# A change to a kernel

A Trainium2 kernel in raw Bass. Each change is traced through the code before it is run; then its result is given, and at the end why.

## The kernel

This version passes the check below. Parts that the changes do not touch are left out, as marked.

~~~python
from contextlib import ExitStack
import concourse.bass as bass
from concourse import mybir
F32 = mybir.dt.float32
BF16 = mybir.dt.bfloat16
U32 = mybir.dt.uint32
ALU = mybir.AluOpType
ACT = mybir.ActivationFunctionType
AX = mybir.AxisListType
ENGINE = mybir.EngineType
EVERY_ENGINE = [ENGINE.PE, ENGINE.Activation, ENGINE.Pool, ENGINE.DVE, ENGINE.SP]
P = 128
CT = 4
CW = CT * P
EPS = 1e-5
MASKED = -1.0e30
EXP_IS_ZERO = 104.0
PARTS = ("mamba", "moe0", "linear", "moe1", "decay", "deep", "window", "ffn3")
class Core:
    def __init__(self, nc, ctx, t):
        self.nc, self.ctx, self.t = nc, ctx, t
        self.N = t["x"].shape[0]
        self.T = self.N // P
        self.C = self.T // CT
        self.E = t["moe0_gate_w"].shape[1]
        self.L = 0
        self.bank = [ctx.enter_context(nc.psum_tensor(f"bank{i}", [P, 512], F32)) for i in range(8)]
        self.X = self.sb("X", [P, self.T, P])
        self.xnT = self.sb("xnT", [P, self.N])
        self.Q = 0
        self.sweeps = [range(0, CT), range(CT, self.T)]
        self.stats = self.sb("stats", [P, self.T, 6])
        self.meanvar = self.sb("meanvar", [P, self.T, 2])
        self.veps = self.sb("veps", [P, self.T])
        self.rstd = self.sb("rstd", [P, self.T])
        self.xn = self.sb("xn", [P, 2, CT, P])
# ... lines 37 to 39 left out
        self.mhalf = self.sb("mhalf", [P, 32])
# ... lines 41 to 43 left out
        self.ln_st = self.sem("ln_st")
        self.ln_mv = self.sem("ln_mv")
        self.ln_ve = self.sem("ln_ve")
        self.ln_rs = self.sem("ln_rs")
        self.ln_xn = self.sem("ln_xn")
        self.ln_tr = self.sem("ln_tr")
        self.ln_ev = self.sem("ln_ev")
        ROWS = (self.E * self.T + self.E) * P
# ... lines 52 to 56 left out
        self.step = self.sb("step", [P, max(self.T, self.E + 2 * self.T)])
# ... lines 58 to 66 left out
    def fill(self, sp):
        sp.wait_ge(self.made_blank, 1)
        E, REGION = self.E, self.REGION
        for n in ("moe0", "moe1"):
            for e in range(E):
                rows = self.slots[n][e * REGION:(e + 1) * REGION].rearrange("(b p) r -> p b r", p=P)
                sp.dma_start(rows, self.blank[:, e, None, :].to_broadcast([P, REGION // P, self.ROW])).then_inc(self.filled, 16)
            rows = self.slots[n][E * REGION:].rearrange("(b p) r -> p b r", p=P)
            sp.dma_start(rows, self.blank[:, E:2 * E, :]).then_inc(self.filled, 16)
    def sb(self, name, shape, dt=F32, ctx=None):
        return (ctx or self.ctx).enter_context(self.nc.sbuf_tensor(name, shape, dt))
    def sem(self, name):
        handle = self.nc.alloc_semaphore(name=name)
        self.part_sems.append(handle)
        return handle
    def end_part(self):
        self.nc.clear_and_free_semaphores(self.part_sems)
        self.nc.all_engine_barrier()
        self.part_sems = []
# ... lines 86 to 123 stand in the diff
        behind = 0 if bank is not None else 1
        if L > behind:
            pe.wait_ge(self.ln_ev, L - behind)
        dst = self.norm_bank(L) if bank is None else bank
        for i in range(CT):
            last = pe.transpose(dst[:, i * P:(i + 1) * P], self.xn[:, L % 2, i, :] if kept is None else kept[:, i, 0:P],
                                self.ident[:])
        last.then_inc(self.ln_tr, 1)
    def norm_bank(self, L):
        return self.bank[6 + L % 2]
    def norm_scalar(self, L, dst):
        self.nc.scalar.wait_ge(self.ln_tr, L + 1)
        self.nc.scalar.activation(dst, self.norm_bank(L)[:], ACT.Copy).then_inc(self.ln_ev, 1)
    def end_norm(self):
        self.L += self.C
        self.Q += len(self.sweeps)
def mamba(k):
    nc, t, N, C, T = k.nc, k.t, k.N, k.C, k.T
# ... lines 142 to 144 left out
    R = t["dt_proj_w"].shape[0]
# ... lines 146 to 148 left out
    BC = 2 * NS
    assert H == 2 and BC == 32 and R <= 32
    bank = k.bank
# ... lines 152 to 158 left out
    with tmp:
# ... lines 160 to 169 left out
        A = sb("A", [P, H, NS])
# ... lines 171 to 195 left out
        c_zero, c_id, c_more, c_warm = (k.sem("c_" + n) for n in ("zeroed", "ident", "more", "warm"))
        m_z, m_sel, m_xp = k.sem("m_zeroed"), k.sem("m_sel"), k.sem("m_xp4")
        s_st, s_mv, s_ve, s_rs, s_xn, s_tr, s_tev, s_xo = (
            k.sem("m_" + n) for n in ("stats", "meanvar", "veps", "rstd", "xn", "turned", "xT", "xo"))
        s_cw, s_tw, s_in, s_xc, s_z, s_zev = (k.sem("m_" + n) for n in ("taps_spread", "taps_w", "taps", "xc", "z", "sz"))
# ... lines 201 to 208 left out
        with nc.Block() as block:
# ... lines 210 to 234 left out
            def _(pool):
# ... lines 236 to 241 left out
                g.affine_select(out=k.ident[:], in_=k.ident[:], compare_op=ALU.not_equal, fill=1.0, base=0,
                                pattern=[[-1, P]], channel_multiplier=1).then_inc(c_id, 1)
# ... lines 244 to 452 left out
                def take_turned(c):
                    act.wait_ge(s_tr, c + 1)
                    nc.scalar.activation(xpad[:, PAD + c * CW:PAD + (c + 1) * CW], bank[7][:], ACT.Identity, bias=b1[:],
                                         scale=g1[:]).then_inc(s_tev, 1)
# ... lines 457 to 536 left out
            def _(sp):
                k.fill(sp)
            @block.tensor
            def _(pe):
                def spread(u):
                    c, n = divmod(u, NS)
                    wait(pe, q_dBx, u)
                    nc.tensor.matmul(b_bank[:], sel[:, n, :], BC3[:, cols(c)], start=True, stop=True).then_inc(q_b, 1)
                    wait(pe, q_cs, u)
                    if n == 4:
                        wait(pe, o_x1, c)
                    nc.tensor.matmul(c_bank[:], sel[:, NS + n, :], BC3[:, cols(c)], start=True, stop=True)\
                        .then_inc(q_c, 1)
# ... lines 550 to 630 left out
                def take_turned(c):
                    act.wait_ge(f_tr, c + 1)
                    nc.scalar.activation(k.xnT[:, cols(c)], b_bank[:], ACT.Identity, bias=b2[:], scale=g2[:])\
                        .then_inc(f_tev, 1)
# ... lines 635 to 755 left out
        last = nc.vector.max(top[:, i, :], src[:, i, :])
# ... lines 757 to 759 left out
        last = nc.vector.max_index(ti[:, i, :], top[:, i, :], src[:, i, :])
# ... lines 761 to 763 left out
def experts(k, name, gated):
    nc, t, C, T, E = k.nc, k.t, k.C, k.T, k.E
    L0, bank, pre = k.L, k.bank, name
# ... lines 767 to 769 left out
    NT = 2 * T + E - 1
# ... lines 771 to 774 left out
    sem = lambda n: k.sem(f"{name}_{n}")
# ... lines 776 to 795 left out
        place = [sb(f"place{j}", [P, T, E]) for j in range(2)]
        slotf = sb("slotf", [P, 2, T])
        slot = sb("slot", [P, 2 * T], U32)
        over, tiles, ends = sb("over", [P, E, T]), sb("tiles", [P, E]), sb("ends", [P, E])
        past, used = sb("past", [P, NT, E]), sb("used", [P, NT, E])
        who, gone, left, base = (sb(n, [P, NT]) for n in ("who", "gone", "left", "base"))
# ... lines 802 to 827 left out
            def _(sp):
                for dst, src in gates:
                    sp.dma_start(dst, src).then_inc(g_w, 16)
                for dst, src in weights:
                    sp.dma_start(dst, src).then_inc(s_w, 16)
# ... lines 833 to 845 left out
            def _(act):
                for c in range(C):
                    k.norm_scalar(L0 + c, k.xnT[:, c * CW:(c + 1) * CW])
                    tiles = slice(c * CT, (c + 1) * CT)
                    nc.scalar.activation(rows[1][:, tiles, 0:P], rows[0][:, tiles, 0:P], ACT.Copy).then_inc(s_same, 1)
                act.wait_ge(s_v, 2)
                nc.scalar.activation(ex[:], den[:], ACT.Exp).then_inc(g_ex, 1)
# ... lines 853 to 893 left out
                def step(ins):
                    nonlocal n
                    n += 1
                    ins.then_inc(s_v, 1)
                    dve.wait_ge(s_v, n)
# ... lines 899 to 1011 left out
            def _(pool):
                for i in range(NT):
                    pool.wait_ge(s_yw, i + 1)
                    index = xg[:, i % NB, P:P + 1].bitcast(U32)
                    nc.gpsimd.indirect_dma_start(answers, bass.IndirectOffsetOnAxis(index, 0), yw[:, i % NY, :], None)\
                        .then_inc(s_out[i % NY], 16)
# ... lines 1018 to 1124 left out
    nc, t, C, T = k.nc, k.t, k.C, k.T
    L0, bank = k.L, k.bank
# ... lines 1127 to 1129 left out
    sem = lambda n: k.sem("lin_" + n)
# ... lines 1131 to 1142 left out
        lw, s_g, s_p, s_v, s_m, s_h = (sem(n) for n in ("w", "g", "pow", "v", "m", "half"))
# ... lines 1144 to 1147 left out
            def _(sp):
                with nc.allow_non_contiguous_dma(reason="small weights"):
                    for dst, src in ((wqk[:, 0:P], t["lin_wqT"]), (wqk[:, P:2 * P], t["lin_wkT"]), (wv[:], t["lin_wv"]),
                                     (bqk[:, 0:P], t["lin_bq"].rearrange("(o d) -> o d", o=1)),
                                     (bqk[:, P:2 * P], t["lin_bk"].rearrange("(o d) -> o d", o=1)),
                                     (bv[:], t["lin_bv"].rearrange("(d o) -> d o", o=1)),
                                     (gam[:], t["lin_gamma"].partition_broadcast(P))):
                        sp.dma_start(dst, src).then_inc(lw, 16)
            @block.gpsimd
            def _(pool):
                nc.gpsimd.memset(half[:], -0.5).then_inc(s_h, 1)
                k.norm_pool()
                pool.wait_ge(s_h, 1)
                pool.wait_ge(s_v, 2)
                nc.gpsimd.tensor_tensor(nk[:], nk[:], half[:], ALU.pow).then_inc(s_p, 1)
            @block.scalar
            def _(act):
                for c in range(C):
                    k.norm_scalar(L0 + c, k.xnT[:, c * CW:(c + 1) * CW])
                act.wait_ge(s_T, 1)
                nc.scalar.activation(TQ[:], bank[0][:, 0:P], ACT.Copy).then_inc(s_TQ, 1)
# ... lines 1169 to 1249 left out
            def _(pe):
                for c in range(C):
                    if c >= 2:
                        pe.wait_ge(s_x, c - 1)
                    for i in range(CT):
                        dst = bank[c % 2][:, i * P:(i + 1) * P]
                        a = (c * CT + i) * P
                        nc.tensor.matmul(dst, k.xnT[:, a:a + P], M[:], start=True, stop=False)
                        last = nc.tensor.matmul(dst, k.ones[0:1, :], rrow[:], start=False, stop=True)
                    last.then_inc(s_o, 1)
            @block.vector
            def _(dve):
                for c in range(C):
                    dve.wait_ge(s_o, c + 1)
                    xt = k.X[:, c * CT:(c + 1) * CT, :]
                    nc.vector.tensor_tensor(xt, bank[c % 2][:].rearrange("p (i d) -> p i d", i=CT), xt, ALU.add)\
                        .then_inc(s_x, 1)
def deep(k):
    nc, t, C, T, E = k.nc, k.t, k.C, k.T, k.E
    L0, bank = k.L, k.bank
    RING, PROBS, COMB, START = 12, 8, 11, 12
    PARTS3 = 3 * E
    IND = 32
    tmp = ExitStack()
    sb = lambda n, shape, dt=F32: k.sb("deep_" + n, shape, dt, tmp)
    sem = lambda n: k.sem("deep_" + n)
    units = E * C
    with tmp:
# ... lines 1278 to 1296 left out
        s_z, s_sel = sem("zero"), sem("sel")
# ... lines 1298 to 1310 left out
        with nc.Block() as block:
            @block.sync
            def _(sp):
                with nc.allow_non_contiguous_dma(reason="small weights"):
                    for done, loads in ((g_w, ((gw[:], t["deep_gate_w"]),
                                               (gb[:], t["deep_gate_b"].rearrange("(e o) -> e o", o=1)))),
                                        (w_1, ((w1[:], mat("deep_w1")), (c1[:], col("deep_b1")))),
                                        (w_2, ((w2[:], mat("deep_w2")), (c2[:], col("deep_b2")))),
                                        (w_3, ((w3[:], mat("deep_w3")), (c3[:], col("deep_b3"))))):
                        for dst, src in loads:
                            sp.dma_start(dst, src).then_inc(done, 16)
            @block.gpsimd
            def _(pool):
                g = nc.gpsimd
                k.norm_pool()
                g.memset(sel[:], 0.0).then_inc(s_sel, 1)
                g.memset(v3[:], 0.0)
                g.memset(both[:], 0.0).then_inc(s_z, 1)
                for part in range(3):
                    pool.wait_ge(s_sel, part + 1)
                    g.affine_select(out=sel[:], in_=sel[:], compare_op=ALU.not_equal, fill=1.0, base=-E * part,
                                    pattern=[[-1, E], [0, P]], channel_multiplier=1).then_inc(s_sel, 1)
# ... lines 1333 to 1378 left out
                def spread(q):
                    e, c = divmod(q, C)
                    if q == 0:
                        pe.wait_ge(s_sel, 4)
                        pe.wait_ge(s_cte, 2)
                    wait(pe, s_pd, q - 1)
                    nc.tensor.matmul(bank[6 + q % 2][:], sel[:, e, :],
                                     bothT[0:PARTS3, c * CT:(c + 1) * CT, :].rearrange("p i q -> p (i q)"),
                                     start=True, stop=True).then_inc(s_sp, 1)
# ... lines 1388 to 1415 left out
                def take_turned(c):
                    act.wait_ge(k.ln_tr, L0 + c + 1)
                    nc.scalar.activation(k.xnT[:, c * CW:(c + 1) * CW], bank[7][:], ACT.Copy).then_inc(k.ln_ev, 1)
# ... lines 1419 to 1466 left out
            def _(dve):
# ... lines 1468 to 1481 left out
                def step(ins):
                    nonlocal n
                    n += 1
                    ins.then_inc(s_cb, 1)
                    dve.wait_ge(s_cb, n)
                wide = lambda a: a[:, :, None].to_broadcast([P, T, E])
# ... lines 1488 to 1519 left out
                def vstep(ins):
                    nonlocal m
                    m += 1
                    ins.then_inc(s_vs, 1)
                    dve.wait_ge(s_vs, m)
                dve.wait_ge(s_v, units)
                at = lambda a: v3[:, IND + a * E:IND + (a + 1) * E]
# ... lines 1527 to 1539 left out
def softmax_mixer(k, name, windowed):
    nc, t, C, T = k.nc, k.t, k.C, k.T
    bank = k.bank
    HEADS, HD = 16, P // 16
    G = HEADS // 2
    R, RV = 5, 7
    SLOTS = 8
    CONST = 6
    WINDOW = 64
    SCALE = float(HD) ** -0.5
    BW = WINDOW if windowed else P
# ... lines 1551 to 1553 left out
    sem = lambda n: k.sem(f"{name}_{n}")
    with tmp:
        wqkv = sb("wqkv", [P, 3 * P])
        bqkv = None if windowed else sb("bqkv", [P, 3 * P])
        wo = sb("wo", [P, P])
        bo = None if windowed else sb("bo", [P, P])
        MW = HW if windowed else P
        maskf = sb("maskf", [P, 2, MW])
        q_mask = sb("q_mask", [P, 2, MW], BF16)
        k_mask = sb("k_mask", [P, 2, MW], BF16)
        place = None if windowed else sb("place", [P, 2])
# ... lines 1565 to 1569 left out
        qp = [sb(f"qp{i}", [P, HEADS, SLOTS, HD], BF16) for i in range(2)]
        kp = [sb(f"kp{i}", [P, HEADS, SLOTS, HD], BF16) for i in range(2)]
        mp = sb("mp", [P, HEADS, SLOTS, HD], BF16)
        mx = sb("mx", [P, HEADS])
        mleft = sb("mleft", [P, 2, HEADS])
        V = sb("V", [P, RV, HEADS, 32])
        kT = sb("kT", [P, R, G, 2, P], BF16)
# ... lines 1577 to 1583 left out
        square = None if windowed else sb("square", [P, 2, HEADS, HD])
        norm2 = None if windowed else sb("norm2", [P, 2 * HEADS])
        norm2max = None if windowed else sb("norm2max", [P, 2 * HEADS])
        X0 = None if windowed else sb("X0", [P, T, P])
        bf16_bank = lambda b: bank[b][:].bitcast(BF16)
# ... lines 1589 to 1594 stand in the diff
            sem(n) for n in ("s", "mx", "mp", "mt", "q2", "t", "ex", "pv"))
        s_osb, s_t4, s_rec, s_on, s_t1, s_onT, s_pr, s_x, s_nm = (
            sem(n) for n in ("osb", "to_q", "rec", "on", "to_d", "onT", "proj", "x", "norm2"))
        loads = []
        if windowed:
# ... lines 1600 to 1700 stand in the diff
                                               k.identb[:])
                last.then_inc(done, 1)
            def turn_q(pe, y):
                wait(pe, s_raw, min(y + 2, T))
                turn(pe, y, qp, 6, s_tq)
# ... lines 1706 to 1708 left out
            def turn_maxima(pe, y):
                pe.wait_ge(s_mp, 5 * y + 5)
                pe.wait_ge(s_kT, 2 * min(y + 3, T))
                for g in range(G):
                    last = nc.tensor.transpose(bf16_bank(5)[:, g * P:(g + 1) * P],
                                               mp[:, 2 * g:2 * g + 2].rearrange("p h s d -> p (h s d)"), k.identb[:])
                last.then_inc(s_mt, 1)
            def masked(out, mask):
                dst = out[:, 0:2 * HW].rearrange("p (j q) -> p j q", j=2)[:, :, HW - MW:HW]
# ... lines 1718 to 1723 stand in the diff
                out = bank[g % 2]
                masked(out, q_mask)
                both = out[:, 0:2 * HW].rearrange("p (j q) -> p j q", j=2)
                for s, (a, b) in enumerate(((0, BW), (BW, HW))):
                    last = nc.tensor.matmul(both[:, :, a:b], qT[:, y % 3, g, :], kT[:, (y - 1 + s) % R, g, :, P - (b - a):P],
                                            start=False, stop=(s == 1), skip_group_check=True)
# ... lines 1730 to 1735 stand in the diff
                masked(out, k_mask)
                for j in range(2):
                    for s, (a, b) in enumerate(((0, BW), (BW, HW))):
                        last = nc.tensor.matmul(out[:, j * HW + a:j * HW + b], kT[:, (y - 1 + s) % R, g, j, :],
# ... lines 1740 to 1742 left out
            def values(pe, y, m):
# ... lines 1744 to 1746 left out
                pe.wait_ge(s_ex, y * G + 2 * m + 2)
# ... lines 1748 to 1764 left out
            def project(pe, y):
                pe.wait_ge(s_onT, y + 1)
# ... lines 1767 to 1774 stand in the diff
                        if inside(y + 2):
# ... lines 1776 to 1778 left out
                        if w == 1 and before:
# ... lines 1780 to 1790 left out
                        if w == 6 and inside(y + 5):
                            qkv(pe, y + 5)
                        if w == 7 and before:
                            project(pe, y - 1)
            def take_raw(act, y):
                act.wait_ge(s_qkv, y + 1)
# ... lines 1797 to 1802 stand in the diff
                    act.wait_ge(s_raw, y + 1)
# ... lines 1804 to 1806 left out
                wide = lambda a: a[:, :, None, :].to_broadcast([P, HEADS, 3, HD])
                nc.scalar.activation(qp[y % 2][:, :, 2:5, :], wide(qk[:, 0]), ACT.Copy)
# ... lines 1809 to 1814 stand in the diff
                act.wait_ge(s_tq, y + 1)
                wait(act, s_s, G * (y - 2))
# ... lines 1817 to 1822 stand in the diff
                nc.scalar.activation(kT[rows, y % R, :, u, :], bf16_bank(5)[rows, :].rearrange("p (g q) -> p g q", g=G),
                                     ACT.Copy).then_inc(s_kT, 1)
            def weights(act, y, w):
                n = y * G + w
# ... lines 1827 to 1835 stand in the diff
                        if w == 0 and inside(y + 4):
# ... lines 1837 to 1842 left out
                            take_qT(act, y + 3)
# ... lines 1844 to 1849 stand in the diff
                wait(dve, s_sp, 4 * (y - 2) + 1)
                nc.vector.tensor_tensor(raw[:, y % 2, :], bank[6][:, 0:3 * P], bqkv[:], ALU.add).then_inc(s_raw, 1)
            def maximum(dve, y, g):
                dve.wait_ge(s_s, y * G + (g + 1))
                if g == 0:
                    wait(dve, s_mp, 5 * y)
                nc.vector.tensor_reduce(mx[:, 2 * g:2 * g + 2], bank[g % 2][:, 0:2 * HW].rearrange("p (j q) -> p j q", j=2),
# ... lines 1857 to 1862 stand in the diff
                v.tensor_reduce(norm2[:], square[:].rearrange("p a h d -> p (a h) d"), AX.X, ALU.add).then_inc(s_nm, 1)
# ... lines 1864 to 1869 stand in the diff
                v = nc.vector
                v.tensor_copy(at(0), mx[:]).then_inc(s_mp, 1)
                dve.wait_ge(s_mp, 5 * y + 1)
                v.tensor_tensor(mleft[:, 0], mx[:], at(0), ALU.subtract).then_inc(s_mp, 1)
                dve.wait_ge(s_mp, 5 * y + 2)
                v.tensor_copy(at(1), mleft[:, 0]).then_inc(s_mp, 1)
                dve.wait_ge(s_mp, 5 * y + 3)
                v.tensor_tensor(mleft[:, 1], mleft[:, 0], at(1), ALU.subtract).then_inc(s_mp, 1)
                dve.wait_ge(s_mp, 5 * y + 4)
                v.tensor_copy(at(2), mleft[:, 1]).then_inc(s_mp, 1)
            def maxima_onto_q(dve, y):
                dve.wait_ge(s_mt, y + 1)
                wait(dve, s_t, G * (y - 1))
# ... lines 1883 to 1888 left out
            def normalise(dve, y):
# ... lines 1890 to 1892 left out
                nc.vector.reciprocal(rec[:], cols[:, :, HD]).then_inc(s_rec, 1)
# ... lines 1894 to 1899 left out
                nc.vector.tensor_copy(onT[:], bank[7][:, 0:P]).then_inc(s_onT, 1)
# ... lines 1901 to 1911 stand in the diff
                        if w == 1 and before:
                            take_values(dve, y - 1)
                        if w == 3 and before:
# ... lines 1915 to 1927 left out
            def rotate(pool, y):
# ... lines 1929 to 1937 left out
                nc.gpsimd.tensor_tensor(to[:, 0], rot[:, 0], rot[:, 1], ALU.subtract)
                nc.gpsimd.tensor_tensor(to[:, 1], rot[:, 2], rot[:, 3], ALU.add).then_inc(s_rot, 1)
# ... lines 1940 to 1950 stand in the diff
            small, both = sb("small", [P, 2]), sb("both", [1, 4])
            s_f = sem("flag")
            with nc.Block() as block:
# ... lines 1954 to 1968 left out
                def _(pe):
                    pe.wait_ge(s_f, 1)
                    for a in range(2):
                        last = nc.tensor.matmul(bank[0][0:1, a * P:(a + 1) * P], small[:, a:a + 1], k.ident[:],
                                                start=True, stop=True)
                    last.then_inc(s_f, 1)
# ... lines 1975 to 1977 left out
            with nc.If(band_is_enough == 0):
                nc.all_engine_barrier()
                all_keys(k, name, dict(wqkv=wqkv, bqkv=bqkv, wo=wo, qk=raw[:, 0, 0:2 * P], left=left, qp=qp[0], kp=kp[0],
                                       mp=mp, mx=mx, mleft=mleft, V=V[:, 0], ks=kT[:, 0, :, 0, :], qs=qT[:, 0],
                                       q2=q2[:, 0], osb=osb, rec=rec, on=on, onT=onT, X0=X0, pb=pb), tmp)
            nc.all_engine_barrier()
def split_in_parts(k, pool, y, qk, qp, kp, left, s_sp, first=True):
    g = k.nc.gpsimd
    HEADS, HD = qk.shape[2], qk.shape[3]
    count = 5 if first else 4
    wide = lambda a, n: a[:, :, None, :].to_broadcast([P, HEADS, n, HD])
    src = qk
    high, middle, low = (((2, 5, 1), (0, 3, 1)), ((1, 6, 4), (3, 6, 2)), ((0, 1, 1), (4, 5, 1)))
    taken = ((2, 0), (1, 3))
    for n, (qs, ks) in enumerate((high, middle, low)):
# ... lines 1993 to 2001 left out
        g.tensor_tensor(rest[:, 1], src[:, 1], kp[:, :, taken[n][1], :], ALU.subtract).then_inc(s_sp, 1)
        k.wait_alone(pool, s_sp, count * y + 2 * n + count - 3)
        src = rest
def all_keys(k, name, b, tmp):
    nc, T, bank = k.nc, k.T, k.bank
    HEADS, HD = 16, P // 16
    G, ROWS = HEADS // 2, 6 * HD + 4
    unit = lambda n: [2 * (4 * (n // 2) + m) + n % 2 for m in range(4)]
    sb = lambda n, shape, dt=F32: k.sb(f"{name}_all_{n}", shape, dt, tmp)
    sem = lambda n: k.sem(f"{name}_all_{n}")
    kT, qT = sb("kT", [P, T, G * P], BF16), sb("qT", [P, T, G * P], BF16)
    V = sb("V", [P, T, HEADS, HD])
# ... lines 2014 to 2022 left out
    (s_bi, s_xs, s_qkv, s_raw, s_sp, s_kt, s_qt, s_ev, s_ks, s_s, s_tm, s_mx, s_mp, s_mt, s_q2, s_kv, s_t, s_ex, s_pv,
     s_osb, s_t4, s_rec, s_on, s_t1, s_onT, s_pr, s_x) = (
        sem(n) for n in ("bias", "xs", "qkv", "raw", "split", "kt", "qt", "ev", "ks", "s", "tile_max", "mx", "mp", "mt",
                         "q2", "kv", "t", "ex", "pv", "osb", "to_q", "rec", "on", "to_d", "onT", "proj", "x"))
    with nc.Block() as block:
# ... lines 2028 to 2032 left out
                nc.tensor.matmul(dst, xs[:], b["wqkv"][:], start=True, stop=False)
                nc.tensor.matmul(dst, k.ones[0:1, :], b["bqkv"][0:1, :], start=False, stop=True).then_inc(s_qkv, 1)
# ... lines 2035 to 2042 left out
        def _(act):
            copy = lambda dst, src, **kw: nc.scalar.activation(dst, src, ACT.Copy, **kw)
            part = lambda a: bank[6][:, a * P:(a + 1) * P]
            tiles = k.xnT[:].rearrange("p (t q) -> p t q", q=P)
# ... lines 2047 to 2057 left out
        def _(pool):
            g = nc.gpsimd
            n = 0
            def step(ins):
                nonlocal n
                n += 1
                ins.then_inc(s_bi, 1)
                pool.wait_ge(s_bi, n)
            g.memset(zeros[:], 0.0)
            for near, far, sign in ((near_q, far_q, 1), (near_k, far_k, -1)):
                step(g.iota(near[:], pattern=[[0, 4], [sign, P]], base=0, channel_multiplier=-sign,
                            allow_small_or_imprecise_dtypes=True))
# ... lines 2070 to 2188 left out
    nc, t, C = k.nc, k.t, k.C
    L0, bank = k.L, k.bank
# ... lines 2191 to 2194 left out
    sem = lambda n: k.sem("f3_" + n)
# ... lines 2196 to 2205 left out
        lw, s_ab, s_sg, s_a, s_m, s_g, s_y, s_ys, s_x = (
            sem(n) for n in ("w", "ab", "sg", "a", "m", "g", "y", "ys", "x"))
        col = lambda n: t[n].rearrange("(f p) -> p f", p=P)
        mat = lambda n: t[n].rearrange("(f p) o -> p f o", p=P)
        loads = [(w1[:], t["f3_w1"]), (w2[:], t["f3_w2"]), (hw[0][:], mat("f3_h1")), (hw[1][:], mat("f3_h2")),
                 (w3[:], mat("f3_w3")), (sc1[:], col("f3_s1")), (sc2[:], col("f3_s2")), (sch1[:], col("f3_sh1")),
                 (sch2[:], col("f3_sh2")), (s3[:], t["f3_s3"].partition_broadcast(P))]
        with nc.Block() as block:
            @block.sync
            def _(sp):
                with nc.allow_non_contiguous_dma(reason="scale columns"):
                    for dst, src in loads:
                        sp.dma_start(dst, src).then_inc(lw, 16)
            @block.gpsimd
            def _(pool):
                k.norm_pool()
            @block.scalar
            def _(act):
                for c in range(C):
                    k.norm_scalar(L0 + c, k.xnT[:, c * CW:(c + 1) * CW])
            @block.tensor
            def _(pe):
                for c in range(C):
                    k.norm_tensor(L0 + c)
                pe.wait_ge(lw, 16 * len(loads))
            @block.vector
            def _(dve):
                k.norm_vector(L0)
# ... lines 2234 to 2313 left out
        def _(sp):
            sp.dma_start(out.rearrange("(t p) d -> p t d", p=P), k.X[:]).then_inc(k.stored, 16)
            sp.wait_ge(k.stored, 16)
def program(nc, t, out, parts=PARTS):
    with ExitStack() as ctx:
        k = Core(nc, ctx, t)
        for part in parts:
# ... lines 2321 to 2367 left out
def rotary_table(np, n, half, base=10000.0):
# ... lines 2369 to 2389 left out
~~~

## The check

Each version is built for the chip and then run in the instruction-level simulator with its race detector on. The run must end, and the outputs must be finite and agree with the reference within bounds. A version can fail by a data race, a semaphore race, a deadlock, NaN or inf, wrong values, a read of memory that it has not written, or a refusal by the build. The simulator fills memory that was never written with NaN and refuses most reads of bytes that still belong to an earlier tile.

## Change 1, to the kernel above

~~~diff
--- before.py
+++ after.py
@@ -86,38 +86,47 @@
     def wait_alone(self, engine, sem, value):
         engine.wait_ge(sem, value)
         engine.sem_inc(self.passed, 1)
+    def norm_stats(self, h, X=None):
+        v = self.nc.vector
+        X = self.X if X is None else X
+        tiles, done = self.sweeps[h], self.Q + h + 1
+        for i in tiles:
+            last = v.bn_stats(self.stats[:, i, :], X[:, i, :])
+        last.then_inc(self.ln_st, 1)
+        self.wait_alone(v, self.ln_st, done)
+        for i in tiles:
+            last = v.bn_aggr(self.meanvar[:, i, :], self.stats[:, i, :])
+        last.then_inc(self.ln_mv, 1)
+        v.wait_ge(self.ln_mv, done)
+        part = slice(tiles[0], tiles[-1] + 1)
+        v.tensor_scalar(self.veps[:, part], self.meanvar[:, part, 1], EPS, None, ALU.add).then_inc(self.ln_ve, 1)
+    def norm_rows(self, L0, c, X=None, keep=None):
+        v = self.nc.vector
+        X = self.X if X is None else X
+        if c < 2:
+            v.wait_ge(self.ln_rs, self.Q + c + 1)
+        if L0 + c >= 2 and keep is None:
+            v.wait_ge(self.ln_tr, L0 + c - 1)
+        for i in range(CT):
+            n = c * CT + i
+            dst = self.xn[:, (L0 + c) % 2, i, :] if keep is None else keep[:, n, 0:P]
+            last = v.tensor_scalar(dst, X[:, n, :], self.meanvar[:, n, 0:1],
+                                   self.rstd[:, n:n + 1], ALU.subtract, ALU.mult)
+        last.then_inc(self.ln_xn, 1)
     def norm_vector(self, L0, X=None, keep=None):
-        nc, v = self.nc, self.nc.vector
-        X = self.X if X is None else X
-        for h, tiles in enumerate(self.sweeps):
-            done = self.Q + h + 1
-            for i in tiles:
-                last = v.bn_stats(self.stats[:, i, :], X[:, i, :])
-            last.then_inc(self.ln_st, 1)
-            self.wait_alone(v, self.ln_st, done)
-            for i in tiles:
-                last = v.bn_aggr(self.meanvar[:, i, :], self.stats[:, i, :])
-            last.then_inc(self.ln_mv, 1)
-            v.wait_ge(self.ln_mv, done)
-            part = slice(tiles[0], tiles[-1] + 1)
-            v.tensor_scalar(self.veps[:, part], self.meanvar[:, part, 1], EPS, None, ALU.add).then_inc(self.ln_ve, 1)
+        for h in range(len(self.sweeps)):
+            self.norm_stats(h, X)
         for c in range(self.C):
-            if c < 2:
-                v.wait_ge(self.ln_rs, self.Q + c + 1)
-            if L0 + c >= 2 and keep is None:
-                v.wait_ge(self.ln_tr, L0 + c - 1)
-            for i in range(CT):
-                n = c * CT + i
-                dst = self.xn[:, (L0 + c) % 2, i, :] if keep is None else keep[:, n, 0:P]
-                last = v.tensor_scalar(dst, X[:, n, :], self.meanvar[:, n, 0:1],
-                                       self.rstd[:, n:n + 1], ALU.subtract, ALU.mult)
-            last.then_inc(self.ln_xn, 1)
+            self.norm_rows(L0, c, X, keep)
+    def norm_pow(self, h):
+        tiles = self.sweeps[h]
+        part = slice(tiles[0], tiles[-1] + 1)
+        self.nc.gpsimd.tensor_tensor(self.rstd[:, part], self.veps[:, part], self.mhalf[:, part], ALU.pow)\
+            .then_inc(self.ln_rs, 1)
     def norm_pool(self):
-        for h, tiles in enumerate(self.sweeps):
-            part = slice(tiles[0], tiles[-1] + 1)
+        for h in range(len(self.sweeps)):
             self.nc.gpsimd.wait_ge(self.ln_ve, self.Q + h + 1)
-            self.nc.gpsimd.tensor_tensor(self.rstd[:, part], self.veps[:, part], self.mhalf[:, part], ALU.pow)\
-                .then_inc(self.ln_rs, 1)
+            self.norm_pow(h)
     def norm_tensor(self, L, bank=None, kept=None):
         pe = self.nc.tensor
         pe.wait_ge(self.ln_xn, L + 1)
@@ -1589,6 +1598,8 @@
         heads_of = lambda a: a.rearrange("p (h d) -> p h d", d=HD)
         qk_of = lambda i: turned[:] if windowed else raw[:, i % 2, 0:2 * P].rearrange("p (a h d) -> p a h d", a=2, d=HD)
         lw, s_bi, s_z, s_sw = sem("w"), sem("bias"), sem("zero"), sem("scaled")
+        s_kz, s_before, s_qm, s_km, s_place, s_const, s_nb = (
+            sem(n) for n in ("keys_zeroed", "before_first", "q_mask", "k_mask", "place", "constants", "biases"))
         s_qkv, s_raw, s_rot, s_hi, s_V, s_sp, s_tq, s_tk, s_qT, s_kT = (
             sem(n) for n in ("qkv", "raw", "rot", "high", "V", "split", "turn_q", "turn_k", "qT", "kT"))
         s_s, s_mx, s_mp, s_mt, s_q2, s_t, s_ex, s_pv = (
@@ -1600,101 +1611,36 @@
             loads += [(wqkv[:], t[name + "_wqkv"]), (cs[:], t["rotary"].rearrange("(t p) a d -> p t a d", p=P))]
         else:
             spread = lambda n: t[f"{name}_{n}"].partition_broadcast(P)
-            for a, n in enumerate("qkv"):
-                loads += [(wqkv[:, a * P:(a + 1) * P], t[f"{name}_w{n}"]), (bqkv[:, a * P:(a + 1) * P], spread(f"b{n}"))]
+            loads += [(wqkv[:, a * P:(a + 1) * P], t[f"{name}_w{n}"]) for a, n in enumerate("qkv")]
+            loads += [(bqkv[:, a * P:(a + 1) * P], spread(f"b{n}")) for a, n in enumerate("qkv")]
             loads.append((bo[:], spread("bo")))
         loads.append((wo[:], t[name + "_wo"]))
         L0 = k.L
-        with nc.Block() as block:
-            @block.sync
-            def _(sp):
-                for dst, src in loads:
-                    sp.dma_start(dst, src).then_inc(lw, 16)
-            @block.gpsimd
-            def _(pool):
-                n = 0
-                def step(ins):
-                    nonlocal n
-                    n += 1
-                    ins.then_inc(s_bi, 1)
-                    pool.wait_ge(s_bi, n)
-                nc.gpsimd.memset(kT[:], 0.0).then_inc(s_z, 1)
-                k.norm_pool()
-                for dst, sign, parts in ((q_mask, 1, ((BW, BW), (P, 0))), (k_mask, -1, ((BW, P), (P, 0)))):
-                    at = 0
-                    for width, base in (parts if windowed else parts[1:]):
-                        out = maskf[:, :, at:at + width]
-                        at += width
-                        pat = lambda f: [[0, 2], [-f * sign, width]]
-                        step(nc.gpsimd.memset(out, 0.0))
-                        step(nc.gpsimd.affine_select(out=out, in_=out, compare_op=ALU.is_ge, fill=MASKED, base=base,
-                                                     pattern=pat(1), channel_multiplier=sign))
-                        if windowed:
-                            step(nc.gpsimd.affine_select(out=out, in_=out, compare_op=ALU.is_ge, fill=MASKED,
-                                                         base=WINDOW - base, pattern=pat(-1), channel_multiplier=-sign))
-                    step(nc.gpsimd.tensor_copy(dst[:], maskf[:]))
-                pool.wait_ge(s_z, 1)
-                for u in range(2):
-                    before = kT[:, R - 1, :, u, :]
-                    step(nc.gpsimd.affine_select(out=before, in_=before, compare_op=ALU.not_equal, fill=MASKED,
-                                                 base=-(64 * u + CONST * HD + 3), pattern=[[0, G], [0, P]],
-                                                 channel_multiplier=1))
-                if not windowed:
-                    step(nc.gpsimd.iota(place[:, 0:1], pattern=[[0, 1]], base=0, channel_multiplier=1,
-                                        allow_small_or_imprecise_dtypes=True))
-                    step(nc.gpsimd.iota(place[:, 1:2], pattern=[[0, 1]], base=0, channel_multiplier=-1,
-                                        allow_small_or_imprecise_dtypes=True))
-                    pool.wait_ge(s_z, 2)
-                    for i in range(2):
-                        wide = lambda a: a[:, :, None].to_broadcast([P, HEADS, 1])
-                        nc.gpsimd.tensor_copy(qp[i][:, :, CONST, 4:5], wide(place[:, 1:2]))
-                        nc.gpsimd.tensor_copy(kp[i][:, :, CONST, 5:6], wide(place[:, 0:1]))
-            @block.vector
-            def _(dve):
-                v = nc.vector
-                for a in (*qp, *kp, mp, V):
-                    last = v.memset(a[:], 0.0)
-                last.then_inc(s_z, 1)
-                k.norm_vector(L0)
-                if not windowed:
-                    v.memset(norm2max[:], 0.0)
-                    dve.wait_ge(lw, 16 * len(loads))
-                    v.tensor_tensor(X0[:], k.X[:], bo[:, None, :].to_broadcast([P, T, P]), ALU.add)
-                    v.tensor_scalar(bqkv[:, 0:P], bqkv[:, 0:P], SCALE, None, ALU.mult)
-                dve.wait_ge(s_z, 2)
-                v.memset(V[:, :, :, HD], 1.0)
-                for i in range(2):
-                    v.memset(kp[i][:, :, CONST, 0:3], 1.0)
-                    v.memset(qp[i][:, :, CONST, 3], 1.0)
-                    if not windowed:
-                        v.memset(kp[i][:, :, CONST, 4], 1.0)
-                        v.memset(qp[i][:, :, CONST, 5], 1.0)
-                        v.memset(qp[i][:, :, CONST, 6 + i], 1.0)
-                        v.memset(kp[i][:, :, CONST, 7 - i], -float(P))
-            @block.tensor
-            def _(pe):
-                for c in range(C):
-                    k.norm_tensor(L0 + c)
-            @block.scalar
-            def _(act):
-                for c in range(C):
-                    k.norm_scalar(L0 + c, k.xnT[:, c * CW:(c + 1) * CW])
-                act.wait_ge(lw, 16 * len(loads))
-                nc.scalar.activation(wqkv[:, 0:P], wqkv[:, 0:P], ACT.Copy, scale=SCALE)
-        k.end_norm()
         def wait(engine, sem, count):
             if count > 0:
                 engine.wait_ge(sem, count)
         inside = lambda y: 0 <= y < T
         FIRST = -5
         with nc.Block() as block:
+            @block.sync
+            def _(sp):
+                for dst, src in loads:
+                    sp.dma_start(dst, src).then_inc(lw, 16)
             def qkv(pe, y):
+                if y == 0:
+                    pe.wait_ge(lw, 16 * len(loads))
+                    pe.wait_ge(s_sw, 1)
+                pe.wait_ge(k.ln_ev, L0 + y // CT + 1)
                 wait(pe, s_raw, y)
                 wait(pe, s_qT, min(y - 1, T))
                 nc.tensor.matmul(bank[6][:, 0:3 * P], k.xnT[:, y * P:(y + 1) * P], wqkv[:], start=True, stop=True)\
                     .then_inc(s_qkv, 1)
             def turn(pe, y, src, n, done):
                 pe.wait_ge(s_sp, 4 * y + 4)
+                if y < 2:
+                    pe.wait_ge(s_const, y + 1)
+                    if not windowed:
+                        pe.wait_ge(s_place, y + 1)
                 for g in range(G):
                     last = nc.tensor.transpose(bf16_bank(n)[:, g * P:(g + 1) * P],
                                                src[y % 2][:, 2 * g:2 * g + 2].rearrange("p h s d -> p (h s d)"),
@@ -1718,6 +1664,11 @@
                 nc.tensor.matmul(dst, k.identb[:], mask[:], start=True, stop=False, skip_group_check=True)
             def first_pass(pe, y, g):
                 if g == 0:
+                    if y == 0:
+                        pe.wait_ge(s_qm, 1)
+                        pe.wait_ge(s_before, 1)
+                    if y < 3:
+                        pe.wait_ge(s_kz, (1, 1, 2)[y])
                     pe.wait_ge(s_qT, y + 1)
                     pe.wait_ge(s_kT, 2 * (y + 1))
                 wait(pe, s_mx, y * G + (g - 1))
@@ -1730,6 +1681,8 @@
                 last.then_inc(s_s, 1)
             def second_pass(pe, y, g):
                 if g == 0:
+                    if y == 0:
+                        pe.wait_ge(s_km, 1)
                     pe.wait_ge(s_q2, y + 1)
                 wait(pe, s_ex, y * G + (g - 1))
                 out = bank[2 + g % 2]
@@ -1767,8 +1720,11 @@
                 nc.tensor.matmul(bank[7][:, P:2 * P], onT[:], wo[:], start=True, stop=True).then_inc(s_pr, 1)
             @block.tensor
             def _(pe):
+                k.norm_tensor(L0, bank[7])
                 for y in range(FIRST, T + 1):
                     here, before = inside(y), inside(y - 1)
+                    if 1 <= y + 4 < C:
+                        k.norm_tensor(L0 + y + 4, bank[7])
                     for w in range(G):
                         if here:
                             second_pass(pe, y, w)
@@ -1797,6 +1753,8 @@
                 wait(act, s_rot, 2 * (y - 2) + 1)
                 nc.scalar.activation(raw[:, y % 2, :], bank[6][:, 0:3 * P], ACT.Copy).then_inc(s_raw, 1)
             def high_parts(act, y):
+                if y < 2:
+                    act.wait_ge(s_z, 2 + y)
                 if windowed:
                     act.wait_ge(s_rot, 2 * y + 2)
                 else:
@@ -1809,6 +1767,8 @@
                 nc.scalar.activation(kp[y % 2][:, :, 0:3, :], wide(qk[:, 1]), ACT.Copy).then_inc(s_hi, 1)
             def take_V(act, y):
                 act.wait_ge(s_raw, y + 1)
+                if y < 3:
+                    act.wait_ge(s_const, (1, 1, 3)[y])
                 wait(act, s_pv, 4 * (y - RV + 2))
                 nc.scalar.activation(V[:, y % RV, :, 0:HD], heads_of(raw[:, y % 2, 2 * P:3 * P]), ACT.Copy).then_inc(s_V, 1)
             def take_qT(act, y):
@@ -1817,6 +1777,10 @@
                 wait(act, s_q2, y - 2)
                 nc.scalar.activation(qT[:, y % 3].rearrange("p g q -> p (g q)"), bf16_bank(6), ACT.Copy).then_inc(s_qT, 1)
             def take_kT(act, y, u):
+                if y == 0:
+                    act.wait_ge(s_kz, 2)
+                if y == R - 1:
+                    act.wait_ge(s_before, 1)
                 act.wait_ge(s_tk, y + 1)
                 wait(act, s_t, G * (y - R + 2))
                 rows = slice(64 * u, 64 * u + 64)
@@ -1827,9 +1791,25 @@
                 wait(act, s_pv, (n - 4) // 2 + 1)
                 act.wait_ge(s_t, n + 1)
                 nc.scalar.activation(pb[:, w % 4, :], bank[2 + w % 2][:, 0:2 * HW], ACT.Exp).then_inc(s_ex, 1)
+            zero = mp[:].rearrange("p h s d -> p (h s d)")[:, 0:P]
+            def zero_keys(act, a, b):
+                nc.scalar.activation(kT[:, a:b].rearrange("p r g u q -> p (r g u) q"),
+                                     zero[:, None, :].to_broadcast([P, (b - a) * G * 2, P]), ACT.Copy).then_inc(s_kz, 1)
+            def take_turned(act, c):
+                act.wait_ge(k.ln_tr, L0 + c + 1)
+                nc.scalar.activation(k.xnT[:, c * CW:(c + 1) * CW], bank[7][:], ACT.Copy).then_inc(k.ln_ev, 1)
             @block.scalar
             def _(act):
+                act.wait_ge(s_z, 1)
+                zero_keys(act, 0, 2)
+                take_turned(act, 0)
+                act.wait_ge(lw, 16 * len(loads))
+                nc.scalar.activation(wqkv[:, 0:P], wqkv[:, 0:P], ACT.Copy, scale=SCALE).then_inc(s_sw, 1)
                 for y in range(FIRST, T):
+                    if 1 <= y + 4 < C:
+                        take_turned(act, y + 4)
+                    if y == FIRST:
+                        zero_keys(act, 2, R - 1)
                     for w in range(G):
                         if inside(y):
                             weights(act, y, w)
@@ -1844,6 +1824,8 @@
                         if w == 7 and windowed and inside(y + 5):
                             take_raw(act, y + 5)
             def add_bias(dve, y):
+                if y == 0:
+                    dve.wait_ge(s_nb, 1)
                 dve.wait_ge(s_qkv, y + 1)
                 wait(dve, s_hi, y - 1)
                 wait(dve, s_V, y - 1)
@@ -1857,6 +1839,8 @@
                                         AX.X, ALU.max, negate=True).then_inc(s_mx, 1)
             def lengths(dve, y):
                 v = nc.vector
+                if y == 0:
+                    dve.wait_ge(s_nb, 1)
                 dve.wait_ge(s_raw, y + 1)
                 v.tensor_tensor(square[:], qk_of(y), qk_of(y), ALU.mult).then_inc(s_nm, 1)
                 dve.wait_ge(s_nm, 3 * y + 1)
@@ -1864,6 +1848,9 @@
                 dve.wait_ge(s_nm, 3 * y + 2)
                 v.tensor_tensor(norm2max[:], norm2[:], norm2max[:], ALU.max).then_inc(s_nm, 1)
             def split_maxima(dve, y):
+                if y == 0:
+                    dve.wait_ge(s_z, 1)
+                    dve.wait_ge(s_kz, 2)
                 dve.wait_ge(s_mx, y * G + G)
                 wait(dve, s_mt, y)
                 at = lambda n: mp[:, :, CONST, n]
@@ -1901,11 +1888,56 @@
             def add(dve, y):
                 dve.wait_ge(s_pr, y + 1)
                 base = k.X if windowed else X0
+                if y == 0 and not windowed:
+                    dve.wait_ge(s_nb, 2)
                 nc.vector.tensor_tensor(k.X[:, y, :], bank[7][:, P:2 * P], base[:, y, :], ALU.add).then_inc(s_x, 1)
+            def constant_columns(dve, i):
+                v = nc.vector
+                dve.wait_ge(s_z, 2 + i)
+                v.memset(kp[i][:, :, CONST, 0:3], 1.0)
+                if not windowed:
+                    v.memset(kp[i][:, :, CONST, 4], 1.0)
+                    v.memset(qp[i][:, :, CONST, 5], 1.0)
+                    v.memset(qp[i][:, :, CONST, 6 + i], 1.0)
+                    v.memset(kp[i][:, :, CONST, 7 - i], -float(P))
+                v.memset(qp[i][:, :, CONST, 3], 1.0).then_inc(s_const, 1)
+            def clear(dve, *tiles):
+                for a in tiles:
+                    last = nc.vector.memset(a, 0.0)
+                last.then_inc(s_z, 1)
+            def ones_for_sums(dve, a, b, zeroed):
+                dve.wait_ge(s_z, zeroed)
+                nc.vector.memset(V[:, a:b, :, HD], 1.0)
             @block.vector
             def _(dve):
+                v = nc.vector
+                clear(dve, mp[:])
+                k.norm_stats(0)
+                clear(dve, qp[0][:], kp[0][:])
+                k.norm_rows(L0, 0)
+                clear(dve, qp[1][:], kp[1][:], V[:, 0:2], V[:, RV - 1:RV])
+                ones_for_sums(dve, 0, 2, 3)
+                ones_for_sums(dve, RV - 1, RV, 3)
+                constant_columns(dve, 0)
+                constant_columns(dve, 1)
+                if not windowed:
+                    v.memset(norm2max[:], 0.0)
+                    dve.wait_ge(lw, 16 * len(loads))
+                    v.tensor_scalar(bqkv[:, 0:P], bqkv[:, 0:P], SCALE, None, ALU.mult).then_inc(s_nb, 1)
                 for y in range(FIRST, T + 1):
                     before, bias = inside(y - 1), not windowed and inside(y + 5)
+                    if y == FIRST + 1:
+                        k.norm_stats(1)
+                        clear(dve, V[:, 2:RV - 1])
+                        ones_for_sums(dve, 2, RV - 1, 4)
+                        v.nop().then_inc(s_const, 1)
+                        k.norm_rows(L0, 1)
+                    if y == FIRST + 2:
+                        k.norm_rows(L0, 2)
+                        if not windowed:
+                            v.tensor_tensor(X0[:], k.X[:], bo[:, None, :].to_broadcast([P, T, P]), ALU.add).then_inc(s_nb, 1)
+                    if y == FIRST + 3:
+                        k.norm_rows(L0, 3)
                     for w in range(G):
                         if inside(y + 2):
                             maximum(dve, y + 2, w)
@@ -1940,11 +1972,59 @@
                 pool.wait_ge(s_rot, 2 * y + 2)
             @block.gpsimd
             def _(pool):
+                g = nc.gpsimd
+                n = 0
+                def step(ins):
+                    nonlocal n
+                    n += 1
+                    ins.then_inc(s_bi, 1)
+                    pool.wait_ge(s_bi, n)
+                def before_first_tile():
+                    for u in range(2):
+                        before = kT[:, R - 1, :, u, :]
+                        last = g.affine_select(out=before, in_=before, compare_op=ALU.not_equal, fill=MASKED,
+                                               base=-(64 * u + CONST * HD + 3), pattern=[[0, G], [0, P]],
+                                               channel_multiplier=1)
+                    step(last)
+                    g.nop().then_inc(s_before, 1)
+                def mask(dst, sign, parts, done):
+                    at = 0
+                    for width, base in (parts if windowed else parts[1:]):
+                        out = maskf[:, :, at:at + width]
+                        at += width
+                        pat = lambda f: [[0, 2], [-f * sign, width]]
+                        step(g.memset(out, 0.0))
+                        step(g.affine_select(out=out, in_=out, compare_op=ALU.is_ge, fill=MASKED, base=base,
+                                             pattern=pat(1), channel_multiplier=sign))
+                        if windowed:
+                            step(g.affine_select(out=out, in_=out, compare_op=ALU.is_ge, fill=MASKED,
+                                                 base=WINDOW - base, pattern=pat(-1), channel_multiplier=-sign))
+                    step(g.tensor_copy(dst[:], maskf[:]))
+                    g.nop().then_inc(done, 1)
+                step(g.memset(kT[:, R - 1], 0.0))
+                pool.wait_ge(k.ln_ve, k.Q + 1)
+                k.norm_pow(0)
+                before_first_tile()
+                if not windowed:
+                    for a, sign in ((0, 1), (1, -1)):
+                        step(g.iota(place[:, a:a + 1], pattern=[[0, 1]], base=0, channel_multiplier=sign,
+                                    allow_small_or_imprecise_dtypes=True))
+                    for i in range(2):
+                        pool.wait_ge(s_z, 2 + i)
+                        wide = lambda a: a[:, :, None].to_broadcast([P, HEADS, 1])
+                        g.tensor_copy(qp[i][:, :, CONST, 4:5], wide(place[:, 1:2]))
+                        g.tensor_copy(kp[i][:, :, CONST, 5:6], wide(place[:, 0:1])).then_inc(s_place, 1)
+                mask(q_mask, 1, ((BW, BW), (P, 0)), s_qm)
+                pool.wait_ge(k.ln_ve, k.Q + 2)
+                k.norm_pow(1)
                 for y in range(T):
+                    if y == 1:
+                        mask(k_mask, -1, ((BW, P), (P, 0)), s_km)
                     if windowed:
                         rotate(pool, y)
                     pool.wait_ge(s_hi, y + 1)
                     split_in_parts(k, pool, y, qk_of(y), qp[y % 2], kp[y % 2], left, s_sp, first=False)
+        k.end_norm()
         if not windowed:
             bound = float(((P + 1 - EXP_IS_ZERO) / 2.0) ** 2)
             flag = sb("flag", [1, 1], U32)
~~~

### Trace

1. Hunks in order.
- Core: `norm_vector` and `norm_pool` are split into `norm_stats(h)`, `norm_rows(L0, c)` and `norm_pow(h)`; same buffers and ln_* semaphores.
- `softmax_mixer` names: seven new semaphores (s_kz, s_before, s_qm, s_km, s_place, s_const, s_nb).
- Loads are reordered, and the set-up Block is deleted along with its closing join. The load DMAs move into the main Block.
- PE: `qkv`, `turn`, `first_pass` and `second_pass` gain waits. Norm transposes go to bank[7].
- ACT: `high_parts`, `take_V` and `take_kT` gain waits. `zero_keys` (kT slots 0..3, source mp) and `take_turned` (bank 7 to xnT) are new.
- DVE: waits in `add_bias`, `lengths`, `split_maxima` and `add`; clears, ones, constants and norm rows are placed around the loop.
- Pool: kT slot 4, masks, place columns and the two pows; k_mask is built at y == 1. `end_norm` moves after the Block.

2. Core split. The loops are the old ones, one body per call. For c=0, `v.wait_ge(self.ln_rs, self.Q + c + 1)` covers tiles 0..3, which is sweep 0. For c=1 the value Q+2 covers the remaining tiles, so c=2 and c=3 need no further wait. Parts calling `norm_vector` and `norm_pool` emit the same sequence as before.

3. Norm pipeline: can it deadlock? The hard-coded rows 0..3 fit C=4; the value of N is not printed.
- Pool: memset kT[4], wait ln_ve Q+1, `norm_pow(0)`. DVE: clear mp, stats(0), clears, rows(0). PE: `k.norm_tensor(L0, bank[7])` waits ln_xn L0+1 and ln_ev L0, the latter reached in earlier parts. ACT: take_turned(0).
- DVE at y=-4: stats(1), then rows(1), which waits ln_rs Q+2. Pool reaches `norm_pow(1)` after q_mask, before its y loop. In the non-windowed form Pool first waits s_z 2 and 3, which DVE raises before y=-5. No cycle.
- PE and ACT at y=-3, -2, -1 handle c=1, 2, 3. DVE rows(2) at y=-3 needs ln_tr L0+1, already given. Rows(3) at y=-2 needs ln_tr L0+2, which PE gives at the head of y=-3, having waited ln_xn L0+2 from DVE at y=-4.
- PE c=2 needs ln_ev L0+2, from ACT at the head of y=-3. Before that ACT has tile 0 and 1 work, which needs qkv(0) and qkv(1) from chunk 0 and Pool's `rotate(0)`, and Pool needs only DVE's stats(1). Closed.

4. `qkv` against xnT: `pe.wait_ge(k.ln_ev, L0 + y // CT + 1)`. Tile 0 wants L0+1, tile 4 (at y=-1) wants L0+2, given by ACT at y=-3; tile 15 wants L0+4, given at y=-1. wqkv is scaled in place after lw and signalled by s_sw, and qkv(0) waits both.

5. Bank 7 sharing. The other printed users are `onT` (0:P), and `project` and `add` (P:2P), all under `before`, so from y=1. Does anything order ACT's last read, take_turned(3), before them? ACT issues it at the head of y=-1, before any s_ex; `values` waits `s_ex`, and those results feed the later bank 7 writes through DVE. Among the norm chunks `behind = 0` makes PE wait ln_ev L, so no transpose overlaps the previous read.

6. kT zeroing. ACT reads `zero` = the first 128 bf16 elements of mp (two heads of 64), after s_z 1. The target [P, 32, 128] matches the broadcast. DVE next writes mp in `split_maxima`, after `dve.wait_ge(s_kz, 2)`. The second call sits in ACT's own y=-5 trip, before take_kT(0), which waits s_kz 2. Slot 4: Pool's memset is stepped, and both affine_selects precede `step(last)`. The nop raising s_before comes after that wait. first_pass(0) reads slots 4 and 0 after s_before and s_kz 1; take_kT(4) waits s_before and s_t G*1, which covers tile 0's passes.

7. DVE constants. s_z runs 1 (mp), 2 (qp0, kp0), 3 (qp1, kp1, V 0,1,6), 4 (V 2..5); together all seven V slots and both buffer pairs. `high_parts` waits 2+y. `constant_columns` waits 2+i, and its increment rides the last memset. `turn` waits s_const y+1 and, non-windowed, s_place y+1. Pool's columns 4 of qp and 5 of kp are disjoint from DVE's columns in slot CONST.

8. Suspicion: `ones_for_sums(dve, 2, RV - 1, 4)` is followed directly by `v.nop().then_inc(s_const, 1)`. The Trainium skill's page "PSUM — Partial Sum Buffer" says a semaphore increment on a trailing nop is not a completion signal. So s_const 3 may rise while the ones memset runs. What else orders it?
- The zero clear is complete, because `dve.wait_ge(s_z, zeroed)` stands before the memset.
- take_V(2) writes columns 0:HD; the memset writes column HD, so those bytes differ.
- The readers of column HD are the PE value matmuls. Next on DVE comes `norm_rows(L0, 1)`, whose last instruction raises ln_xn to L0+2. The same page calls VectorE's queue strict FIFO, and the VectorE page has each op wait for the pipe to empty. PE waits ln_xn L0+2 at y=-3, long before slot 2 is used, and ACT waits ln_tr L0+2 behind that. The early nop therefore reaches no unfinished data.
- Can the nop overtake the increment to 2? No: the wait for s_z 4 follows a clear issued after constant_columns(1).

9. Slots 0, 1 and 6 of V: their ones are issued before constant_columns(0), whose end gives s_const 1, and take_V(0) and take_V(1) wait for it. values(0), reading slot 6 and slot 0, comes after take_V through s_V on lines partly left out.

10. Non-windowed extras. norm2max memset precedes the bqkv scaling that raises s_nb to 1; `lengths` and `add_bias` wait 1. X0 raises 2 at y=-3 and `add(0)` waits 2. bo is loaded because DVE waited on all of lw. The first write of k.X is `add(0)` at y=1, which also waits `s_pr`, given by PE after its wait on ln_xn for rows(3).

11. Windowed cs read by Pool in `rotate`: its own waits are left out. If it waits s_raw, take_raw on ACT already followed ACT's lw wait. The set-up Block formerly supplied that order by its closing join.

12. Masks. Every maskf write is stepped through s_bi, so k_mask's memset at Pool y=1 follows q_mask's copy. Is s_km needed before Pool gets there? second_pass(0) runs at PE y=0, and Pool y=1 needs only split(0), hence s_hi 1 from ACT at about y=-4. No cycle. Nops for s_qm and s_km follow the step's wait.

13. Semaphore raisers: s_z, s_const and s_nb by DVE only, s_kz and s_sw by ACT, s_before, s_place, s_qm and s_km by Pool. `lw` is waited only at its full total. No wait has two competing raisers.

14. Weighing: no fault was found in the printed lines. The riskiest access is the ones column behind the nop, closed by ln_xn from `norm_rows(L0, 1)`; the remaining exposure is in the omitted waits of `rotate` and `values`. The forecast is a pass.

Verdict before the run: it passes the check (chance of passing: 80 in 100).

### Result

The version passed the check.

## Why change 1 passed

A near version deadlocked:

~~~text
DeadlockException: Deadlock detected!
simulate(): machine quiescent with 17 timeline(s) still parked — deadlock:
  core 0 I-10177: parked on SemWait { wait: SyncWait { sync_type: semaphore, id: 120, ant_name: Some("decay_constants"), wait_mode: sem_ge_imm, wait_value: Some(4), wait_reg: None }, receive_overhead_ns: 12 }
  core 0 I-12824: parked on SemWait { wait: SyncWait { sync_type: semaphore, id: 129, ant_name: Some("decay_turn_k"), wait_mode: sem_ge_imm, wait_value: Some(2), wait_reg: None }, receive_overhead_ns: 8 }
[cut]
~~~

From that version to this one:

~~~diff
--- before.py
+++ after.py
@@ -1639,5 +1639,5 @@
                 pe.wait_ge(s_sp, 4 * y + 4)
                 if y < 2:
-                    pe.wait_ge(s_const, 2 * (y + 1))
+                    pe.wait_ge(s_const, y + 1)
                     if not windowed:
                         pe.wait_ge(s_place, y + 1)
~~~

The easiest place to break was the count behind `pe.wait_ge(s_const, y + 1)` in `turn`. The code raises `s_const` three times in all. `constant_columns(dve, 0)` and `constant_columns(dve, 1)` each raise it once, on the last memset of their pair of buffers, and `v.nop().then_inc(s_const, 1)` raises it once more for the ones of V slots 2 to 5.

`turn` needs pair y % 2, so for y = 0 and 1 the thresholds are 1 and 2. Each is reached exactly when that pair's constants are written. The non-windowed form also waits `s_place` for Pool's own columns.

The near version asked for `2 * (y + 1)`: 2, then 4. The first is met and the second cannot be, because the count ends at 3. The message prints the wait: `decay_constants` with `wait_value: Some(4)`. Parked on `decay_turn_k` at 2 is likely ACT in `take_kT` for y = 1, whose `act.wait_ge(s_tk, y + 1)` needs the transposes that `turn` never issues.

The deciding rule comes from the code: a wait above the total of a semaphore's increments never ends. The message confirms the value.

On a chip. No chip run of this version is shown, and a pass in the simulator leaves that open.

The trace in hindsight. The forecast was right. Step 7 decided it, matching `turn` to the increments of `constant_columns`, with step 8 supplying the third increment.

Step 8 is false in "the VectorE page has each op wait for the pipe to empty": that page adds that a next op that is not held starts earlier. The FIFO queue and the wait on `ln_xn` remain as its grounds.

Step 3's "Pool needs only DVE's stats(1)" leaves out the wait for `k.ln_ve` at `k.Q + 1`, but stats(0) comes before stats(1) on DVE, so the later wait covers it. Step 12's "Pool y=1 needs only split(0)" leaves out `rotate(pool, y)` for y = 0 when windowed, but that call comes before split(0) on Pool.

Steps 3, 5, 9, 11 and 12 rest partly on left-out lines. The pass settles `rotate` and `values` for the simulator only.

To carry over. When a set-up barrier is replaced by per-buffer semaphores, add up every increment of each new semaphore and compare the total and its order with the threshold at each wait, for every value of the loop index that reaches it.
